# A change to a kernel

A Trainium2 kernel in raw Bass. Each change is traced through the code before it is run; then its result is given, and at the end why.

## The inputs

From the reference program:

~~~python
kernel_name = 'mk_seq_preln_d1_jaxref_r4_775e1c'
~~~

The reference program's inputs, by name, type and shape:

~~~text
L0_attn_x: float32 [16, 512, 256]
L0_attn_alpha: float32 []
L0_attn_Wq: float32 [256, 256]
L0_attn_bq: float32 [256]
L0_attn_Wk: float32 [256, 256]
L0_attn_bk: float32 [256]
L0_attn_Wv: float32 [256, 256]
L0_attn_bv: float32 [256]
L0_attn_W_o: float32 [16, 16, 16]
L0_attn_Wfc: float32 [256, 256]
L0_attn_bfc: float32 [256]
L0_ffn_W1: float32 [8, 256, 512]
L0_ffn_b1: float32 [8, 512]
L0_ffn_W3: float32 [8, 256, 512]
L0_ffn_b3: float32 [8, 512]
L0_ffn_W2: float32 [8, 512, 256]
L0_ffn_b2: float32 [8, 256]
L0_ffn_Wg: float32 [256, 8]
L0_ffn_bg: float32 [8]
L0_ffn_Wf: float32 [256, 256]
L0_ffn_bf: float32 [256]
~~~

## The kernel

This version passes the check below. Parts that the changes do not touch are left out, as marked.

~~~python
import numpy as np
import concourse.bass as bass
from concourse import mybir
from contextlib import ExitStack
F32 = mybir.dt.float32
F16 = mybir.dt.float16
BF16 = mybir.dt.bfloat16
I32 = mybir.dt.int32
U32 = mybir.dt.uint32
U16 = mybir.dt.uint16
ALU = mybir.AluOpType
ACT = mybir.ActivationFunctionType
AX = mybir.AxisListType
P = 128
B, S, D, H, HD = 16, 512, 256, 16, 16
MAX_W, MIN_W = 120, 24
HALF_MAX = MAX_W // 2
NT = S // P
NC = D // P
PAIRS = H // 2
Q = 64
NK = S // Q
ROUNDS = 2 * NK
WIN = Q + 2 * HALF_MAX
MAX_LEAD = 3
VALUE_LAG = 2
HELD = 6
EPS = 1e-5
NE, HID, TOPK = 8, 512, 2
FT = 256
NB = FT // P
MIN_TILES = 2
FILL = MIN_TILES * FT
FILL_ROWS = 512
FILLS = FILL // FILL_ROWS
KC = HID // P
TOKENS = B * S
REGION = TOKENS + FILL
META = 6
M_TOKEN, M_GATE, M_SECOND = 0, 2, 4
USED = 4
ROW = 2 * D + META
NOWHERE = 1 << 20
NEG = -1e30
BOUND = 1.01 * float(np.sqrt(D * P))
W_TINY = 2.0 ** -30
X_SCALE = 2.0 ** 10
W_TOP = 2.0 ** 14
QK_TOP = 2.0 ** 11
M_SCALE = 2.0 ** 14
M_WQ, M_WK, M_WV, M_BQ, M_BK = range(5)
M_EB = 5
N_MAG = M_EB + 2 * NE
N_MATS, MAT = 3, NC * HID
assert MAT == KC * D
def window(k):
    lo, hi = max(0, Q * k - HALF_MAX), min(S, Q * k + Q + HALF_MAX)
    return lo, hi, lo - (Q * k - HALF_MAX)
def exists(b):
    return 0 <= b < B
def wait(eng, sem, value):
    if value <= 0:
        return
    eng.wait_ge(sem, value)
def after(eng, sem, value):
    if isinstance(value, int) and value <= 0:
        return
    eng.wait_ge(sem, value)
LEAD_BATCHES = 2
# ... lines 70 to 78 stand in the diff
    for b in range(LEAD_BATCHES):
        order.extend(("T", b, c) for c in range(NC))
        order.extend(("QK", b, k) for k in range(4))
    for i in range(FIRST_STEP, LAST_STEP + 1):
        for n in sorted(JOB_SLOTS):
            stage, ahead, k = JOB_SLOTS[n]
            if exists(i + ahead):
                order.append((stage, i + ahead, k))
    return {job: n for n, job in enumerate(order)}
JOBS = shared_bank_jobs()
def job(stage, b, k):
    n = JOBS[(stage, b, k)]
    return n % 2, n // 2, n // 2 + 1
def filled(eng, s_full, stage, b, k):
    if exists(b):
        bank, _, value = job(stage, b, k)
        eng.wait_ge(s_full[bank], value)
def taken(eng, s_free, stage, b, k):
    if exists(b):
        bank, _, value = job(stage, b, k)
        eng.wait_ge(s_free[bank], value)
def max_round(i, n):
    r = ROUNDS * (i + 1) + n + MAX_LEAD
    return r if MAX_LEAD <= r < ROUNDS * B else None
def value_round(i, n):
    r = ROUNDS * i + n - VALUE_LAG
    return r if 0 <= r < ROUNDS * B else None
def loaded_expert(i):
    return (i + 1) // 2 if i % 2 and 0 <= (i + 1) // 2 < NE else None
def split_expert(i):
    return i // 2 if i % 2 == 0 and 0 <= i // 2 < NE else None
def stored_expert(i):
    return (i - 1) // 2 if i % 2 and 0 <= (i - 1) // 2 < NE else None
T_COUNT, T_FIRST, T_FILL, T_LAST = range(4)
def fill(nc, sp, io, kept, e, s_fill):
    at = sp.value_load(kept["table"][0:1, T_FILL, e:e + 1], min_val=e * REGION, max_val=e * REGION + TOKENS)
    for part in range(FILLS):
        sp.dma_start(io["routed"][bass.ds(at + part * FILL_ROWS, FILL_ROWS), :].rearrange("(p b) r -> p b r", p=P), kept["fill_rows"][:]).then_inc(s_fill, 16)
def build_setup(nc, io, keep):
    with ExitStack() as ctx:
        def sb(name, shape, dt=F32):
            return ctx.enter_context(nc.sbuf_tensor(name, shape, dt))
        def sem(name):
            return ctx.enter_context(nc.semaphore(name))
        w_in = {n: sb(f"w_in_{n}", [P, NC, D]) for n in ("q", "k", "v")}
        wfc = sb("wfc", [P, NC, D])
        wo_blocks = sb("wo_blocks", [P, NC, P])
        b_cols = sb("b_cols", [P, 2 * NC])
        mag = sb("mag", [P, N_MAG])
        mag_all = sb("mag_all", [P, N_MAG])
        mag_pow = sb("mag_pow", [P, N_MAG])
# ... lines 130 to 388 left out
def build_attention(nc, io, keep):
    with ExitStack() as ctx:
# ... lines 391 to 398 left out
        x2 = sb("x2_sb", [P, NT, D])
# ... lines 400 to 417 left out
        st2 = sb("st2", [P, NT, 6])
# ... lines 419 to 453 left out
        s_stack = [[sem(f"s_stack{gk}{p}") for p in range(2)] for gk in range(2)]
# ... lines 455 to 473 left out
        def _(sp):
            def after_round(i, n):
                if exists(i):
# ... lines 477 to 487 left out
            def stack(b, gk, w):
                dst = (qs, ks)[w][b % 2]
                wait(sp, s_st, ROUNDS * (b - 2) + NK * gk + NK)
                sp.wait_ge(s_stage[w], 16 * STAGE_DMAS * (b + 1))
                for e in range(2):
                    src = qk_dram[b % 2, w, gk, e].rearrange("r (d h s) t -> (r d) h (s t)", d=HD, h=2)
                    sp.dma_start(dst[Q * e:Q * e + 3 * HD, :, :].rearrange("p (h g s) t -> p g h (s t)", h=2, g=2)[:, gk],
                                 src).then_inc(s_stack[gk][b % 2], 16)
# ... lines 496 to 504 left out
            def store_max(b):
                taken(sp, s_free, "M", b, 0)
# ... lines 507 to 511 left out
            def store(b):
                sp.wait_ge(s_xo, b + 1)
                for t in range(NT):
                    sp.dma_start(io["out"][b, P * t:P * t + P, :], x2[:, t, :]).then_inc(s_x2st, 16)
            load_x(0)
            load_x(1)
            for b in range(LEAD_BATCHES):
# ... lines 519 to 521 left out
                for gk in range(2):
                    for w in range(2):
                        stack(b, gk, w)
            for i in STEPS:
# ... lines 526 to 531 left out
                if exists(i + 2) and i > FIRST_STEP:
                    after_round(i, 2)
                    stage(i + 2, 1)
                if exists(i + 5):
# ... lines 536 to 539 left out
                if exists(i + 2) and i > FIRST_STEP:
                    for w in range(2):
                        stack(i + 2, 0, w)
                if exists(i + 3):
                    stage(i + 3, 0)
                if exists(i + 1):
                    store_max(i + 1)
                if exists(i - 1):
# ... lines 548 to 558 left out
        def _(pool):
# ... lines 560 to 567 left out
            def split_qk(b, k):
                taken(pool, s_free, "QK", b, k)
                nc.gpsimd.tensor_tensor(qk_lo[:, k, :], qf[:, k, :], qk_hi[:, k, :], ALU.subtract).then_inc(s_qk, 1)
# ... lines 571 to 576 left out
                pool.drain()
                nc.gpsimd.tensor_scalar(keep["token"][:], keep["token"][:], float(S), 0.0, ALU.add, ALU.add)
                pool.drain()
            def scatter(b, j):
                if j == 0:
                    pool.wait_ge(s_placed, b + 1)
                if j:
                    words = rows[b % 3][:, :, 2 * D:ROW]
                    pool.wait_ge(s_scat[b % 3], 128 * (b // 3) + 64)
                    nc.gpsimd.tensor_copy(words[:, :, M_GATE:M_GATE + 2].bitcast(F32)[:, :, 0],
                                          words[:, :, M_SECOND:M_SECOND + 2].bitcast(F32)[:, :, 0])
                    pool.drain()
                for t in range(NT):
                    nc.gpsimd.indirect_dma_start(out=io["routed"], out_offset=bass.IndirectOffsetOnAxis(
                        ap=slots[b % 3][:, j, t:t + 1], axis=0), in_=rows[b % 3][:, t, :].bitcast(U16), in_offset=None).then_inc(s_scat[b % 3], 16)
            def all_magnitudes(e):
                pool.wait_ge(s_wsum, e + 1)
                nc.gpsimd.tensor_tensor(w_all[:], w_sum[:], keep["half"][:], ALU.pow).then_inc(s_wall, 1)
            def low_weights(e, k):
                pool.wait_ge(s_whi, 3 * e + k + 1)
                nc.gpsimd.tensor_tensor(w_lo[:, k, :], w_mat[:, k, :], w_hi[:, k, :], ALU.subtract).then_inc(s_wlo, 1)
            def residual_bias(b):
                pool.wait_ge(s_xn, b + 1)
                nc.gpsimd.tensor_tensor(xt[b % HELD][:], xt[b % HELD][:], keep["bfc_row"][:, None, :].to_broadcast([P, NT, D]), ALU.add).then_inc(s_res, 1)
            def second_norm(b):
                pool.wait_ge(s_mv2, b + 1)
                rstd(var2, rs2).then_inc(s_rs2, 1)
            def low_rows(b):
                pool.wait_ge(s_hi2, b + 1)
                nc.gpsimd.tensor_tensor(rows[b % 3][:, :, D:2 * D], x2n[:], rows[b % 3][:, :, 0:D], ALU.subtract).then_inc(s_lo2, 1)
            for b in range(LEAD_BATCHES):
                norm(b)
                for k in range(4):
                    split_qk(b, k)
            norm(2)
            for i in STEPS:
                if exists(i - 2):
                    low_rows(i - 2)
                if split_expert(i) is not None:
                    all_magnitudes(split_expert(i))
                if stored_expert(i) is not None:
                    low_weights(stored_expert(i), 2)
                if exists(i - 3) and i - 3 < PROMPT:
                    scatter(i - 3, 0)
                if exists(i + 3):
                    split_qk(i + 3, 0)
                if exists(i - 1):
                    second_norm(i - 1)
                if exists(i - 2):
                    note(i - 2)
                if exists(i):
# ... lines 628 to 638 stand in the diff
                    for j in range(TOPK):
                        scatter(i - 2, j)
                if split_expert(i) is not None:
                    low_weights(split_expert(i), 0)
                    low_weights(split_expert(i), 1)
            for p in range(3):
                pool.wait_ge(s_scat[p], 16 * TOPK * NT * len(range(p, B, 3)))
        @block.scalar
        def _(act):
            def norm(b):
                act.wait_ge(s_rs1, b + 1)
                filled(act, s_full, "T", b - 1, 1)
                for t in range(NT):
                    last = nc.scalar.activation(xn[:, t, :], xt[b % HELD][:, t, :], ACT.Identity, bias=shift1[:, t:t + 1], scale=rs1[:, t:t + 1])
                last.then_inc(s_xn, 1)
            def transposed_hi(b, c):
                if c == 0:
                    filled(act, s_full, "V", b - 2, 1)
                bank, _, full = job("T", b, c)
                act.wait_ge(s_full[bank], full)
                nc.scalar.activation(xh[b % 2][:, c, :], p_sh[:, bank, :], ACT.Copy).then_inc(s_xh, 1)
            def scaled_qk(b, k):
                bank, _, full = job("QK", b, k)
                wait(act, s_qk, 4 * b + k - 3)
                wait(act, s_stage[k // 2], 16 * STAGE_DMAS * b)
                act.wait_ge(s_full[bank], full)
                nc.scalar.activation(qf[:, k, :], p_sh[:, bank, :], ACT.Identity, bias=keep["qk_bias"][:, k:k + 1],
                                     scale=unscale[:, k // 2:k // 2 + 1])
                nc.scalar.activation(qk_hi[:, k, :], p_sh[:, bank, :], ACT.Identity, bias=keep["qk_bias"][:, k:k + 1],
                                     scale=unscale[:, k // 2:k // 2 + 1]).then_inc(s_free[bank], 1)
            def scaled_values(b, k):
                if k == 0:
                    wait(act, s_pv, ROUNDS * (b - 2))
                bank, _, full = job("V", b, k)
                act.wait_ge(s_full[bank], full)
                nc.scalar.activation(v[b % 3][:, 4 * k:4 * k + 4, :, 0:HD].rearrange("p j u d -> p (j u) d"),
                                     p_sh[:, bank, :].rearrange("p (n d) -> p n d", d=HD), ACT.Copy, scale=unscale[:, 2:3]).then_inc(s_free[bank], 1)
            def exps(b, n):
                r = ROUNDS * b + n
                lo, hi, _ = window(n % NK)
                act.wait_ge(s_st, r + 1)
                wait(act, s_pv, r - 2)
                nc.scalar.activation(probs[r % 3][:, :, 0:hi - lo].rearrange("p (e s) w -> p e s w", e=2),
                                     p_exp[:, :, 0:2 * WIN].rearrange("p e (s w) -> p e s w", s=2)[:, :, :, 0:hi - lo],
                                     ACT.Exp, scale=unscale[:, 3:4]).then_inc(s_pr, 1)
            def maxima(b):
                bank, _, full = job("M", b, 0)
                act.wait_ge(s_full[bank], full)
                wait(act, s_mrow, 16 * MROW_DMAS * b)
                nc.scalar.activation(m_rows[:], p_sh[0:Q, bank, 0:P], ACT.Copy, scale=-1.0 / M_SCALE).then_inc(s_free[bank], 1)
            def gate_operand(b, c):
                bank, _, full = job("G", b, c)
                act.wait_ge(s_full[bank], full)
                nc.scalar.activation(xt2[:, c, :], p_sh[:, bank, :], ACT.Copy).then_inc(s_free[bank], 1)
            def logit_rows(b):
                bank, _, full = job("G", b, 2)
                act.wait_ge(s_full[bank], full)
                nc.scalar.activation(lg_rows[:], p_sh[:, bank, 0:P], ACT.Copy).then_inc(s_free[bank], 1)
            def high_rows(b):
                act.wait_ge(s_x2n, b + 1)
                wait(act, s_scat[b % 3], 128 * (b // 3))
                nc.scalar.activation(rows[b % 3][:, :, 0:D], x2n[:], ACT.Copy).then_inc(s_hi2, 1)
            def load_weights(e, k):
                if k == 0:
                    wait(act, s_wlo, 3 * e)
                for c in range(NC):
                    if k < 2:
                        act.dma_start(w_mat[:, k, HID * c:HID * c + HID], io[("W1", "W3")[k]][e, P * c:P * c + P, :]).then_inc(s_wld, 16)
                    else:
                        act.dma_start(w_mat[:, k, HID * c:HID * c + HID], io["w2f"][e, :, HID * c:HID * c + HID]).then_inc(s_wld, 16)
            def spread_magnitudes(e, k):
                if k == 0:
                    act.wait_ge(s_wmag, 3 * e + 3)
                    act.dma_start(mag_dram[e], w_mag[:]).then_inc(s_magw, 16)
                else:
                    act.wait_ge(s_magw, 16 * e + 16)
                    wait(act, s_wsum, e)
                    act.dma_start(w_rows[:], mag_dram[e].rearrange("(a q) k -> a q k", a=1).to_broadcast([P, P, N_MATS])).then_inc(s_magr, 16)
            def squares(e, k):
                if k == 0:
                    act.wait_ge(s_wld, 96 * e + 96)
                    wait(act, s_wst, 16 * (2 * N_MATS + 1) * e)
                nc.scalar.activation(w_hi[:, k, :], w_mat[:, k, :], ACT.Square, accum_out=w_mag[:, k:k + 1]).then_inc(s_wmag, 1)
            def scaled_weights(e, k):
                act.drain()
                if k == 0:
                    act.wait_ge(s_winv, e + 1)
                nc.scalar.activation(w_mat[:, k, :], w_mat[:, k, :], ACT.Copy, scale=w_inv[:, k:k + 1])
                act.drain()
                nc.scalar.activation(w_hi[:, k, :], w_mat[:, k, :], ACT.Copy).then_inc(s_whi, 1)
            def gate_exp(b):
                act.wait_ge(s_lg, b + 1)
                nc.scalar.activation(ge[:], lg[:], ACT.Exp).then_inc(s_ge, 1)
            for b in range(LEAD_BATCHES):
                norm(b)
                for c in range(NC):
                    transposed_hi(b, c)
                for k in range(4):
                    scaled_qk(b, k)
            for i in STEPS:
# ... lines 739 to 744 stand in the diff
                        if n in (0, 1):
                            scaled_values(i + 1, n)
                        if n == 13:
                            maxima(i + 1)
                    if exists(i + 3):
                        if n in (2, 3):
# ... lines 751 to 759 stand in the diff
                        if n == 11:
                            high_rows(i - 1)
                        if n == 14:
                            logit_rows(i - 1)
                    if loaded_expert(i) is not None:
                        if n in (4, 6, 10):
                            load_weights(loaded_expert(i), (4, 6, 10).index(n))
                        if n in (13, 14, 15):
                            squares(loaded_expert(i), n - 13)
                    if split_expert(i) is not None:
                        if n in (0, 2):
                            spread_magnitudes(split_expert(i), n // 2)
                        if n in (10, 13, 14):
                            scaled_weights(split_expert(i), (10, 13, 14).index(n))
        @block.vector
        def _(dve):
            def over_experts(x):
                return x[:, :, None].to_broadcast([P, NT, NE])
            def part_stats(x, st, tiles):
                for t in tiles:
                    nc.vector.bn_stats(st[:, t, :], x[:, t, :])
            def stats(st, mv, var, s_mv):
                dve.drain()
                for t in range(NT):
                    nc.vector.bn_aggr(mv[:, t, :], st[:, t, :])
                dve.drain()
                nc.vector.tensor_scalar(var[:], mv[:, :, 1], EPS, X_SCALE ** -2, ALU.add, ALU.mult).then_inc(s_mv, 1)
            def normalise(dst, x, mv, rs):
                for t in range(NT):
                    last = nc.vector.tensor_scalar(dst[:, t, :], x[:, t, :], mv[:, t, 0:1], rs[:, t:t + 1], ALU.subtract, ALU.mult)
                return last
            def first_stats(b):
                dve.drain()
                for t in range(NT):
                    nc.vector.bn_aggr(mv1[:, t, :], st1[:, t, :])
                dve.drain()
                wait(dve, s_rs1, b)
                nc.vector.tensor_scalar(less1[:], mv1[:, :, 0], -1.0, None, ALU.mult)
                nc.vector.tensor_scalar(var1[:], mv1[:, :, 1], EPS, X_SCALE ** -2, ALU.add, ALU.mult).then_inc(s_mv1, 1)
            def norm_part_stats(b, tiles):
                dve.wait_ge(s_x[b % HELD], 16 * NT * (b // HELD + 1))
                part_stats(xt[b % HELD], st1, tiles)
            def transposed_lo(b, c):
                bank, _, _ = job("T", b, c)
                dve.wait_ge(s_xh, 2 * b + c + 1)
                nc.vector.tensor_tensor(xl[b % 2][:, c, :], p_sh[:, bank, :], xh[b % 2][:, c, :],
                                        ALU.subtract).then_inc(s_free[bank], 1)
            def magnitudes(e):
                dve.wait_ge(s_magr, 16 * e + 16)
                nc.vector.tensor_reduce(out=w_sum[:], in_=w_rows[:].rearrange("p q k -> p k q"), axis=AX.X, op=ALU.max).then_inc(s_wsum, 1)
            def weight_scales(e):
                dve.wait_ge(s_wall, e + 1)
                nc.vector.tensor_scalar(w_inv[:], w_all[:], W_TINY, None, ALU.max)
                dve.drain()
                nc.vector.tensor_scalar(w_inv[:].bitcast(U32), w_inv[:].bitcast(U32), 0x7F800000, None, ALU.bitwise_and)
                dve.drain()
                nc.vector.reciprocal(w_inv[:], w_inv[:])
                dve.drain()
                nc.vector.tensor_scalar(w_inv[:], w_inv[:], W_TOP, None, ALU.mult).then_inc(s_winv, 1)
            def row_max(r):
                b, gk, k = r // ROUNDS, r % ROUNDS // NK, r % NK
                lo, hi, _ = window(k)
                if r % ROUNDS == 0:
                    filled(dve, s_full, "M", b - 2, 0)
                dve.wait_ge(s_sc, r + 1)
                maxes = mx[:, b % 2, 0:Q].rearrange("p (e s k) -> p e s k", e=2, k=NK)[:, :, 2 * gk:2 * gk + 2, k]
                nc.vector.tensor_reduce(out=maxes, in_=p_max[:, :, 0:2 * WIN].rearrange("p e (s w) -> p e s w", s=2)[:, :, :, 0:hi - lo],
                                        axis=AX.X, op=ALU.max).then_inc(s_mx, 1)
            def take_out(b, gk):
                if gk == 0:
                    filled(dve, s_full, "D", b - 1, 1)
                dve.wait_ge(s_pv, ROUNDS * b + NK * gk + NK)
                for half in range(2):
                    nc.vector.transpose(out_t[:, half, :], p_out[:, half, :]).then_inc(s_taken, 1)
            def divide(b, gk):
                dve.drain()
                blocks = out_t[:].rearrange("p h (c r) -> p h c r", r=32)
                nc.vector.reciprocal(sums[:], blocks[:, :, :, HD])
# ... lines 838 to 843 stand in the diff
                if k == 0:
                    dve.wait_ge(s_res, b + 1)
                    wait(dve, s_x2st, 16 * NT * b)
                bank, _, full = job("D", b, k)
                dve.wait_ge(s_full[bank], full)
                nc.vector.tensor_tensor(x2[:, 2 * k:2 * k + 2, :], p_sh[:, bank, :].rearrange("p (t d) -> p t d", t=2),
                                        xt[b % HELD][:, 2 * k:2 * k + 2, :], ALU.add).then_inc(s_free[bank], 1)
            def second_norm(b):
                dve.wait_ge(s_rs2, b + 1)
                filled(dve, s_full, "G", b - 1, 1)
                wait(dve, s_lo2, b)
                normalise(x2n, x2, mv2, rs2).then_inc(s_x2n, 1)
            def residual_out(b):
                dve.drain()
                nc.vector.tensor_tensor(x2[:], x2[:], keep["bf_row"][:, None, :].to_broadcast([P, NT, D]), ALU.add).then_inc(s_xo, 1)
            def logits(b):
                bank, _, full = job("G", b, 3)
                dve.wait_ge(s_full[bank], full)
                nc.vector.scalar_tensor_tensor(lg[:], p_sh[:, bank, 0:P].rearrange("p (t e) -> p t e", t=NT)[:, :, 0:NE], 1.0 / X_SCALE,
                                               keep["bg_row"][:, None, :].to_broadcast([P, NT, NE]), ALU.mult, ALU.add).then_inc(s_free[bank], 1)
                dve.drain()
                nc.vector.tensor_reduce(out=gm[:], in_=lg[:], axis=AX.X, op=ALU.max)
                dve.drain()
                nc.vector.tensor_tensor(lg[:], lg[:], over_experts(gm), ALU.subtract).then_inc(s_lg, 1)
            def softmax_gates(b):
                dve.wait_ge(s_ge, b + 1)
                nc.vector.tensor_reduce(out=gs[:], in_=ge[:], axis=AX.X, op=ALU.add)
                dve.drain()
                nc.vector.reciprocal(gs[:], gs[:])
                dve.drain()
                nc.vector.tensor_tensor(gates[:], ge[:], over_experts(gs), ALU.mult)
            def choose(b, j):
                dve.drain()
                if j == 0:
                    wait(dve, s_noted, b)
                nc.vector.tensor_reduce(out=gw[j][:], in_=gates[:], axis=AX.X, op=ALU.max)
                dve.drain()
                nc.vector.tensor_tensor(one[j][:], gates[:], over_experts(gw[j]), ALU.is_ge)
                dve.drain()
                nc.vector.tensor_tensor(pick[:], one[j][:], keep["expert_row"][:, None, :].to_broadcast([P, NT, NE]), ALU.mult)
                dve.drain()
                nc.vector.tensor_reduce(out=first[j][:], in_=pick[:], axis=AX.X, op=ALU.max)
                dve.drain()
                nc.vector.tensor_tensor(one[j][:], pick[:], over_experts(first[j]), ALU.is_equal)
                dve.drain()
                if j == 0:
                    nc.vector.scalar_tensor_tensor(gates[:], one[0][:], -2.0, gates[:], ALU.mult, ALU.add)
                else:
                    nc.vector.tensor_tensor(chosen[:], one[0][:], one[1][:], ALU.add).then_inc(s_ch, 1)
            def place(b):
                bank, _, full = job("R", b, 0)
# ... lines 895 to 913 left out
                nc.vector.tensor_tensor(fill_f[:], runs[:], keep["region_row"][:], ALU.subtract)
                nc.vector.tensor_copy(table[:, T_FILL, :], runs[:])
                dve.drain()
                nc.vector.tensor_scalar(cnt_i[:], fill_f[:], float(FT - 1), None, ALU.add)
                dve.drain()
                nc.vector.tensor_scalar(cnt_i[:], cnt_i[:], FT.bit_length() - 1, None, ALU.logical_shift_right)
                dve.drain()
                nc.vector.tensor_scalar(cnt_f[:], cnt_i[:], float(MIN_TILES), None, ALU.max)
                dve.drain()
                nc.vector.tensor_copy(table[:, T_COUNT, :], cnt_f[:])
                for e in range(NE):
                    nc.vector.tensor_tensor(first_f[:, e + 1:e + 2], first_f[:, e:e + 1], cnt_f[:, e:e + 1], ALU.add)
                    dve.drain()
                nc.vector.tensor_scalar(table[:, T_LAST, :], first_f[:, 1:NE + 1], -1.0, None, ALU.add)
                nc.vector.tensor_copy(table[:, T_FIRST, :], first_f[:, 0:NE]).then_inc(s_tab, 1)
            def expert_scales():
                dve.wait_ge(s_mags, 48)
                nc.vector.tensor_scalar(mags[:], mags[:], W_TINY, None, ALU.max)
                dve.drain()
                nc.vector.tensor_scalar(w_pow[:].bitcast(U32), mags[:].bitcast(U32), 0x7F800000, None, ALU.bitwise_and)
                for k in range(2):
                    nc.vector.scalar_tensor_tensor(bound[:, k, :], mags[:, :, k], BOUND, keep["b_mag"][:, k, :], ALU.mult, ALU.add)
                dve.drain()
                nc.vector.tensor_tensor(bound[:, 0, :], bound[:, 0, :], bound[:, 1, :], ALU.mult)
                for k in range(2):
                    nc.vector.tensor_scalar(keep["undo13"][:, k, :], w_pow[:, :, k], 1.0 / (W_TOP * X_SCALE), None, ALU.mult)
                dve.drain()
                nc.vector.tensor_scalar(bound[:, 0, :].bitcast(U32), bound[:, 0, :].bitcast(U32), 0x7F800000, None, ALU.bitwise_and)
                dve.drain()
                nc.vector.reciprocal(keep["h_scale"][:], bound[:, 0, :])
                nc.vector.scalar_tensor_tensor(keep["undo2"][:], w_pow[:, :, 2], 1.0 / (W_TOP * W_TOP), bound[:, 0, :], ALU.mult, ALU.mult)
                dve.drain()
                nc.vector.tensor_scalar(keep["h_scale"][:], keep["h_scale"][:], W_TOP, None, ALU.mult)
                def over_parts(x):
                    return x[:, :, None].to_broadcast([P, NE, KC])
                nc.vector.tensor_tensor(keep["undo"][:], keep["undo13"][:, 0, :], keep["undo13"][:, 1, :], ALU.mult)
                nc.vector.tensor_tensor(keep["b13"][:, 0], keep["b13"][:, 0], over_parts(keep["undo13"][:, 1, :]), ALU.mult)
                nc.vector.reciprocal(keep["redo3"][:], keep["undo13"][:, 1, :])
                dve.drain()
                nc.vector.tensor_tensor(keep["b13"][:, 1], keep["b13"][:, 1], over_parts(keep["redo3"]), ALU.mult)
            for b in range(LEAD_BATCHES):
                norm_part_stats(b, range(NT))
                first_stats(b)
                for c in range(NC):
                    transposed_lo(b, c)
            norm_part_stats(2, range(NT))
            first_stats(2)
            for r in range(MAX_LEAD):
                row_max(r)
            for i in STEPS:
                for n in range(ROUNDS):
                    r = max_round(i, n)
                    if r is not None:
                        row_max(r)
                    if exists(i + 3):
                        if n in (3, 4):
                            transposed_lo(i + 3, n - 3)
# ... lines 971 to 1002 stand in the diff
                            magnitudes(split_expert(i))
                        if n == 8:
                            weight_scales(split_expert(i))
# ... lines 1006 to 1012 stand in the diff
            dve.drain()
        @block.tensor
        def _(pe):
            def shared(stage, b, k):
                bank, free, _ = job(stage, b, k)
                wait(pe, s_free[bank], free)
                return bank
            def transposes(stage, b, c, src, ready):
                bank = shared(stage, b, c)
                if c == 0:
                    pe.wait_ge(ready, b + 1)
                for t in range(NT):
                    last = nc.tensor.transpose(p_sh[:, bank, P * t:P * t + P], src[:, t, P * c:P * c + P], keep["ident"][:])
                last.then_inc(s_full[bank], 1)
            def project(b, k):
                n, m = "qk"[k // 2], k % 2
                bank = shared("QK", b, k)
                if k == 0:
                    for c in range(NC):
                        taken(pe, s_free, "T", b, c)
                terms = [(keep[f"w{n}_hi"], xh), (keep[f"w{n}_hi"], xl), (keep[f"w{n}_lo"], xh)]
                for j, (w, x) in enumerate(terms):
                    for c in range(NC):
                        last = nc.tensor.matmul(p_sh[:, bank, :], w[:, c, P * m:P * m + P], x[b % 2][:, c, :],
                                                start=(j == 0 and c == 0), stop=(j == 2 and c == NC - 1))
                last.then_inc(s_full[bank], 1)
            def values(b, k):
                terms = [(xh, keep["wv_hi"]), (xh, keep["wv_lo"]), (xl, keep["wv_hi"])]
                bank = shared("V", b, k)
                for j in range(4):
                    q0 = Q * (4 * k + j)
                    for term, (x, w) in enumerate(terms):
                        for c in range(NC):
                            for half in range(2):
                                last = nc.tensor.matmul(p_sh[Q * half:Q * half + Q, bank, P * j:P * j + P], x[b % 2][:, c, q0:q0 + Q],
                                                        w[:, c, P * half:P * half + P], start=(term == 0 and c == 0),
                                                        stop=(term == 2 and c == NC - 1), tile_position=(0, Q * half), skip_group_check=True)
                last.then_inc(s_full[bank], 1)
            def masked_scores(scores, n, left, right, depth):
                gk, k = n // NK, n % NK
                lo, hi, off = window(k)
                for e in range(2):
                    for half in range(2):
                        out = scores[Q * half:Q * half + Q, e, 0:2 * WIN].rearrange("p (s w) -> p s w", s=2)[:, :, 0:hi - lo]
                        nc.tensor.matmul(out, keep["ident_bf"][Q * e:Q * e + Q, Q * e:Q * e + Q],
                                         keep["mask"][Q * e:Q * e + Q, None, off:off + hi - lo].to_broadcast([Q, 2, hi - lo]), start=True,
                                         stop=False, tile_position=(Q * e, Q * half), skip_group_check=True)
                for s in range(2):
                    for e in range(2):
                        for half in range(2):
                            pr, rows_of = HALF * half + 2 * gk + s, slice(Q * e, Q * e + depth)
# ... lines 1064 to 1078 left out
            def weigh_values(r):
                b, gk, k = r // ROUNDS, r % ROUNDS // NK, r % NK
# ... lines 1081 to 1084 left out
                if k == 0:
                    wait(pe, s_taken, 2 * (2 * b + gk))
                pe.wait_ge(s_pr, r + 1)
                for g in range(4):
                    for half in range(2):
                        rows_of = slice(Q * half, Q * half + Q)
                        last = nc.tensor.matmul(p_out[32 * g:32 * g + 32, half, lo:hi], v[b % 3][rows_of, k, 4 * gk + g, :],
# ... lines 1092 to 1094 left out
            def transpose_max(b):
                bank = shared("M", b, 0)
# ... lines 1097 to 1107 left out
            def gate_logits(b):
                bank = shared("G", b, 2)
                for c in range(NC):
                    taken(pe, s_free, "G", b, c)
                for c in range(NC):
                    for t in range(NT):
                        last = nc.tensor.matmul(p_sh[GW * t:GW * t + GW, bank, 0:P], keep["wg"][:, c, :], xt2[:, c, P * t:P * t + P],
                                                start=(c == 0), stop=(c == NC - 1), tile_position=(0, GW * t), skip_group_check=True)
                last.then_inc(s_full[bank], 1)
            def turn_logits(b):
                bank = shared("G", b, 3)
                taken(pe, s_free, "G", b, 2)
                nc.tensor.transpose(p_sh[:, bank, 0:P], lg_rows[:], keep["ident"][:]).then_inc(s_full[bank], 1)
            def rank(b):
                bank = shared("R", b, 0)
                pe.wait_ge(s_ch, b + 1)
                flat = chosen[:].rearrange("p t e -> p (t e)")
                for t in range(NT):
                    nc.tensor.matmul(p_sh[:, bank, NT * NE:NT * NE + NE], keep["ones_bf"][:], chosen[:, t, :], start=(t == 0), stop=(t == NT - 1))
                for shift in range(1, NT):
                    nc.tensor.matmul(p_sh[:, bank, NE * shift:NE * NT], keep["ones_bf"][:], flat[:, 0:NE * (NT - shift)], start=(shift == 1), stop=False,
                                     skip_group_check=True)
                nc.tensor.matmul(p_sh[:, bank, 0:NT * NE], keep["before_bf"][:], flat, start=False, stop=True,
                                 skip_group_check=True).then_inc(s_full[bank], 1)
            for b in range(LEAD_BATCHES):
                for c in range(NC):
                    transposes("T", b, c, xn, s_xn)
                for k in range(4):
                    project(b, k)
            for r in range(MAX_LEAD):
                score_for_max(r)
            for i in STEPS:
                for n in range(ROUNDS):
                    r = max_round(i, n)
                    if r is not None:
                        score_for_max(r)
                    if exists(i):
                        score_for_exp(i, n)
                    r = value_round(i, n)
                    if r is not None:
                        weigh_values(r)
                    if exists(i + 1):
                        if n in (0, 1):
                            values(i + 1, n)
                        if n == 13:
                            transpose_max(i + 1)
                    if exists(i + 3):
                        if n in (2, 3):
                            transposes("T", i + 3, n - 2, xn, s_xn)
                        if n in QK_SLOTS:
                            project(i + 3, QK_SLOTS.index(n))
                    if exists(i - 1):
                        if n in (4, 5):
                            output(i - 1, n - 4)
                        if n in (10, 11):
                            transposes("G", i - 1, n - 10, x2n, s_x2n)
                        if n == 14:
# ... lines 1165 to 1171 stand in the diff
        return ctx.enter_context(nc.sbuf_tensor(name, shape, dt))
    keep = {"ident": sb("ident", [P, P]), "ident_h": sb("ident_h", [P, P], F16), "bf_row": sb("bf_row", [P, D]),
            "runs": sb("runs", [P, NE]), "expert_row": sb("expert_row", [P, NE])}
    return keep
def build_attention_kept(nc, ctx, keep):
    def sb(name, shape, dt=F32):
        return ctx.enter_context(nc.sbuf_tensor(name, shape, dt))
    for n in ("q", "k", "v"):
        keep[f"w{n}_hi"] = sb(f"w{n}_hi", [P, NC, D], F16)
        keep[f"w{n}_lo"] = sb(f"w{n}_lo", [P, NC, D], F16)
    keep["wc"] = sb("wc", [P, NC, D])
    keep["wg"] = sb("wg", [P, NC, GW])
    keep["bg_row"] = sb("bg_row", [P, 8])
    keep["bfc_row"] = sb("bfc_row", [P, D])
    keep["before_bf"] = sb("before_bf", [P, P], BF16)
    keep["ones_bf"] = sb("ones_bf", [P, P], BF16)
    keep["token"] = sb("token", [P, NT])
    keep["region_row"] = sb("region_row", [P, NE])
    keep["ident_bf"] = sb("ident_bf", [P, P], BF16)
    keep["mask"] = sb("mask", [P, WIN], BF16)
    keep["neg_half"] = sb("neg_half", [P, NT])
    keep["half"] = sb("half", [P, N_MATS])
    keep["unscale"] = sb("unscale", [P, 4])
    keep["qk_bias"] = sb("qk_bias", [P, 2 * NC])
    keep["qs"] = [sb(f"qs{p}", [P, PAIRS, S], F16) for p in range(2)]
    keep["ks"] = [sb(f"ks{p}", [P, PAIRS, S], F16) for p in range(2)]
    keep["v"] = [sb(f"v{p}", [P, NK, H // 2, 2 * HD]) for p in range(3)]
    keep["mx"] = sb("mx", [P, 2, P])
def build_experts(nc, io, kept):
    with ExitStack() as ctx:
        def sb(name, shape, dt=F32):
            return ctx.enter_context(nc.sbuf_tensor(name, shape, dt))
        def pb(name, shape, dt=F32):
            return ctx.enter_context(nc.psum_tensor(name, shape, dt))
        def sem(name):
            return ctx.enter_context(nc.semaphore(name))
        w = [kept["w_first"]] + [[sb(f"w_{n}{e}", [P, N_MATS, MAT], F16) for n in ("hi", "lo")] for e in range(1, NE)]
        columns, opener = sb("columns", [P, 2, NC, FT], U16), sb("opener", [1, 2], U16)
        words = sb("words", [P, NB, USED], U16)
        tokens, tick = sb("tokens", [P, NB, 2], U16), sb("tick", [P, NB + 1])
        xt = sb("xt_parts", [P, 2, NC, FT], F16)
        t1 = [sb(f"t1_{m}", [P, FT]) for m in range(KC)]
        t3 = [sb(f"t3_{q}", [P, 2, FT]) for q in range(2)]
        hf = [sb(f"hf_{q}", [P, 2, FT]) for q in range(2)]
        h = [sb(f"h_{n}", [P, KC, FT], F16) for n in ("hi", "lo")]
        y = sb("y", [P, NB, D])
        yw = sb("yw", [P, NB, D])
        p_h = pb("p_h", [P, KC, 2, FT])
        p_y = pb("p_y", [P, NB, D])
        s_w = [sem(f"s_w{e}") for e in range(NE)]
        s_fill, s_rows, s_words, s_tc = sem("s_fill"), sem("s_rows"), sem("s_words"), sem("s_tc")
# ... lines 1223 to 1463 left out
~~~

## The check

Each version is built for the chip and then run in the instruction-level simulator with its race detector on. The run must end, and the outputs must be finite and agree with the reference within bounds. A version can fail by a data race, a semaphore race, a deadlock, NaN or inf, wrong values, a read of memory that it has not written, or a refusal by the build. The simulator fills memory that was never written with NaN and refuses most reads of bytes that still belong to an earlier tile. The race detector takes semaphore waits and drains, with what follows from them, as order. Queue order serves between TensorE's matmuls and transposes, except in the row-tile case below; on another engine it does not order a compute instruction's write after an earlier compute instruction's read, whatever the distance. It also counts as data races, when nothing orders them, two engines on one PSUM bank and 32-partition quadrant, reads included; two matmuls from different row tiles of one tiling mode into one bank and quadrant; and two Pool instructions in which different Q7 cores both read or both write the same 16 partitions, the cores being counted from each operand's start partition. A wait on an engine's compute instruction covers its earlier compute instructions. Most reads of SBUF or PSUM bytes last written under another tensor's name are refused, padding included.

## Change 1, to the kernel above

~~~diff
--- before.py
+++ after.py
@@ -70,9 +70,9 @@
 FIRST_STEP, LAST_STEP = -1, B + 1
 PROMPT = B - 3
 JOB_SLOTS = {0: ("V", 1, 0), 1: ("V", 1, 1), 2: ("T", 3, 0), 3: ("T", 3, 1), 4: ("D", -1, 0), 5: ("D", -1, 1), 6: ("QK", 3, 0),
-             7: ("R", -2, 0), 8: ("QK", 3, 1), 9: ("QK", 3, 2), 10: ("G", -1, 0), 11: ("G", -1, 1), 12: ("QK", 3, 3), 13: ("M", 1, 0),
+             7: ("QK", 3, 1), 8: ("QK", 3, 2), 9: ("QK", 3, 3), 10: ("G", -1, 0), 11: ("G", -1, 1), 12: ("R", -2, 0), 13: ("M", 1, 0),
              14: ("G", -1, 2), 15: ("G", -1, 3)}
-QK_SLOTS = (6, 8, 9, 12)
+QK_SLOTS = (6, 7, 8, 9)
 GW = 32
 def shared_bank_jobs():
     order = []
@@ -628,11 +628,10 @@
                     residual_bias(i)
                 if exists(i + 3):
                     split_qk(i + 3, 1)
+                    split_qk(i + 3, 2)
+                    split_qk(i + 3, 3)
                 if exists(i + 4):
                     norm(i + 4)
-                if exists(i + 3):
-                    split_qk(i + 3, 2)
-                    split_qk(i + 3, 3)
                 if exists(i - 3) and i - 3 < PROMPT:
                     scatter(i - 3, 1)
                 if exists(i - 2) and i - 2 >= PROMPT:
@@ -739,6 +738,8 @@
                 for n in range(ROUNDS):
                     if exists(i):
                         exps(i, n)
+                    if exists(i - 2) and n == 0:
+                        gate_exp(i - 2)
                     if exists(i + 3) and n == 0:
                         norm(i + 3)
                     if exists(i + 1):
@@ -751,9 +752,6 @@
                             transposed_hi(i + 3, n - 2)
                         if n in QK_SLOTS:
                             scaled_qk(i + 3, QK_SLOTS.index(n))
-                    if exists(i - 2):
-                        if n == 1:
-                            gate_exp(i - 2)
                     if exists(i - 1):
                         if n in (10, 11):
                             gate_operand(i - 1, n - 10)
@@ -838,6 +836,7 @@
                 dve.drain()
                 nc.vector.tensor_tensor(att_t[:].rearrange("p (c h d) -> p h c d", h=2, d=HD), blocks[:, :, :, 0:HD],
                                         sums[:, :, :, None].to_broadcast([P, 2, S // 32, HD]), ALU.mult)
+            def turn_back(b, gk):
                 dve.drain()
                 nc.vector.transpose(att[:, gk, :], att_t[:]).then_inc(s_att, 1)
             def residual(b, k):
@@ -971,32 +970,38 @@
                     if exists(i - 2):
                         if n == 0:
                             logits(i - 2)
-                        if n == 2:
+                        if n == 1:
                             softmax_gates(i - 2)
-                        if n in (3, 4):
-                            choose(i - 2, n - 3)
+                        if n in (4, 5):
+                            choose(i - 2, n - 4)
                     if exists(i - 1):
                         if n == 1:
                             take_out(i - 1, 1)
                         if n == 2:
                             divide(i - 1, 1)
+                        if n == 3:
+                            turn_back(i - 1, 1)
                         if n in (5, 6):
                             residual(i - 1, n - 5)
+                        if n == 6:
+                            part_stats(x2, st2, range(2))
                         if n == 7:
                             dve.drain()
-                            part_stats(x2, st2, range(NT))
+                            part_stats(x2, st2, range(2, NT))
                             stats(st2, mv2, var2, s_mv2)
                     if exists(i):
                         if n == 9:
                             take_out(i, 0)
                         if n == 10:
                             divide(i, 0)
+                        if n == 11:
+                            turn_back(i, 0)
                     if exists(i - 1):
                         if n == 9:
                             second_norm(i - 1)
                         if n == 11:
                             residual_out(i - 1)
-                    if exists(i - 2) and n == 8:
+                    if exists(i - 2) and n == 13:
                         place(i - 2)
                     if split_expert(i) is not None:
                         if n == 5:
@@ -1006,7 +1011,7 @@
                     if exists(i + 4):
                         if n in (11, 12):
                             norm_part_stats(i + 4, range(2 * (n - 11), 2 * (n - 11) + 2))
-                        if n == 13:
+                        if n == 14:
                             first_stats(i + 4)
             expert_tables()
             expert_scales()
@@ -1165,7 +1170,7 @@
                             gate_logits(i - 1)
                         if n == 15:
                             turn_logits(i - 1)
-                    if exists(i - 2) and n == 7:
+                    if exists(i - 2) and n == 12:
                         rank(i - 2)
 def build_kept(nc, ctx):
     def sb(name, shape, dt=F32):
~~~

### Trace

1. Hunks in order.
- `JOB_SLOTS`, `QK_SLOTS`: QK jobs move to slots 6, 7, 8, 9 and R to slot 12; `p_sh` banks, `s_full`, `s_free`.
- Pool: `split_qk(i+3, 2)` and `(i+3, 3)` go before `norm(i+4)`; `qk_lo`, `s_qk`, `s_rs1`.
- ACT: `gate_exp(i-2)` moves from n=1 to n=0, right after `exps`; `ge`, `s_ge`.
- `divide` is split; `turn_back` does the drain and the transpose `att_t` to `att`, with `s_att`.
- DVE loop: `softmax_gates` n=2 to 1; `choose` n=3,4 to 4,5; `turn_back` at n=3 and 11; `part_stats(x2, st2, range(2))` at n=6, `range(2, NT)` at 7; `place` n=8 to 13.
- `first_stats(i+4)` n=13 to 14.
- PE: `rank` n=7 to 12.

2. Job order. The PE loop issues V 0,1; T 2,3; D 4,5; QK 6 to 9; G 10,11; R 12; M 13; G 14,15, one job per slot. `shared_bank_jobs` sorts by the same slot numbers, so issue order and job number agree. In a full middle step, 16 jobs mean that slot parity differs from the bank only by a constant offset. R at 12 is released by `place` on DVE at n=13, and G2 at PE n=14 waits for that. QK0 needs D0 freed (DVE n=5), QK1 needs D1 (DVE n=6), QK2 needs QK0 (ACT n=6), QK3 needs QK1 (ACT n=7), and G0 needs QK2 (ACT n=8). Each release is in an earlier slot of its engine, so no cycle shows.

3. Can two increments of one `s_free[bank]` be unordered? Job n starts only after `wait(pe, s_free[bank], free)` with free = n // 2, so all earlier jobs of that bank have already been released. The increments stay in sequence.

4. Pool. From `split_qk(i+3,0)` on, its order is now `split_qk(i+3,0)`, `second_norm(i-1)`, `note(i-2)`, `residual_bias(i)`, splits 1 to 3, `norm(i+4)`, the later scatters, `low_weights`. `second_norm` needs `s_mv2` (DVE n=7), and DVE n=9 waits for `s_rs2`; ahead of it in Pool stands QK0, taken by ACT at n=6. Splits 2 and 3 need ACT n=8 and 9. `norm(i+4)` presumably needs `first_stats` at n=14 (its body is left out), and its user is ACT at the next step's n=0. Moving the splits ahead removes a dependence instead of adding one.
The `scatter(i-2, 0)` calls of the tail (i >= 15) wait for `s_placed` from n=13. `split_expert` stops at i=14, so no weight work stands behind them.

5. ACT stage waits. `scaled_qk(i+3, 2)` at n=8 waits for `s_stage[1]` of batch i+2, which SP issues after `after_round(i, 2)`. That body is left out; on its name it concerns round 2, well before n=8.

6. `gate_exp`. At n=0 DVE runs `logits(i-2)`, whose job G3 was issued at n=15 of the previous step; its last instruction increments `s_lg`. ACT waits for `s_lg`, and DVE n=1 waits for `s_ge`. Is `ge` overwritten while the previous `softmax_gates` still reads it? That read precedes the instruction that increments `s_lg` and has drains behind it. `gates` and `gs` are rewritten after the drains inside `logits`. Ordered.

7. `divide` and `turn_back`. `divide(i-1,1)` at n=2 writes `att_t`; `turn_back` at n=3 begins with `dve.drain()`. The next `divide`, at n=10, begins with a drain as well, which orders the rewriting of `att_t` behind the transpose read. `take_out(i,0)` at n=9 rewrites `out_t` after the drains of n=3 and n=7. PE `output(i-1, 0)` at n=4 needs `att` from DVE n=3, which is earlier. `att` half 0 for batch i is written at n=11, after `residual(i-1, 1)` saw D1 full.

8. `choose` at n=4,5 and `place` at n=13. `chosen` for batch i-2 is complete at n=5, and `rank` at PE n=12 waits for `s_ch`. `place` waits for R; the next write of `chosen` is at n=5 of the next step, behind it. `one` and `first` are likewise untouched until then.

9. `norm_part_stats` runs at 11 and 12 and writes `st1`; `first_stats` at 14 opens with a drain. No new gap there.

10. Split `part_stats`. Step i=1 is the first with batch 0. At n=5, `residual(0, 0)` writes x2[:, 0:2, :] and increments `s_free` of D0's bank. At n=6, `residual(0, 1)` writes x2[:, 2:4, :], and then `part_stats(x2, st2, range(2))` reads x2[:, 0, :] and x2[:, 1, :]. Previously every `bn_stats` stood behind the `dve.drain()` at n=7. What orders the write of n=5 before the read of n=6?
- A drain? After `residual(0,0)`, n=5 has only `magnitudes` in steps with a split expert, a wait and a reduce. At n=6 stand `row_max`, `residual(0,1)` and `bn_stats`. `transposed_lo` is at 3,4, and `choose`, which has drains, now ends at n=5 ahead of `residual` in the loop body. None.
- The wait in `residual(0,1)` on `s_full` of D1? PE issues D1 at n=5 on the other bank; its `shared` wait concerns job D1-2, which is T1, not D0. It does not cover `residual(0,0)`.
- The wait in `row_max` on `s_sc`? At PE n=6 `score_for_max` precedes `project`, and only `project(3+i, 0)` waits for D0's release. An `s_mx` wait in the score code can cover at most `row_max` of n=5, which DVE issues before `residual(0,0)`. Part of that score code is left out; the printed PE loop puts the D0 wait after it.
- `magnitudes` waits for `s_magr`, from a DMA chain unrelated to D0.
So no path leads back to the write.

11. Does VectorE's queue close it? In the Trainium skill's VectorE page, the pipeline flush between instructions is not a visibility fence: a same-engine read after write needs a semaphore. The same page measured that one intervening operation removed the stale read, and here there are at least two (`row_max`, `residual(0,1)`). Real data might therefore be right, but the check counts semaphore waits and drains as order, and this pair has neither. Program distance is not a listed order for it.

12. Does the second half suffer? x2[:, 2:4] is read at n=7 behind the drain, and `stats` drains again before `bn_aggr` of `st2`. Only tiles 0 and 1 are exposed.

13. Weighing. The job renumbering, the Pool order, the gate chain and the transpose split all close. The pair `residual(b,0)` write and `bn_stats` read of x2[:, 0:2, :] recurs for every batch, first at i=1, on every schedule. The forecast is a data race on `x2`; the remaining doubt is whether the detector lets intervening Vector instructions order a read after a write.

Verdict before the run: it fails with a data race (chance of passing: 24 in 100).

### Result

The version failed with a data race.

~~~text
RaceCondition: Single-core race (core 0)
READ(x2_sb) without proper synchronization with prior op WRITE(x2_sb) which is DVE instruction #181, but this READ is only synchronized with DVE instructions through #180.
Prior Instruction I-4283 : DVE TensorTensor wait:S[s_full0]>=18 out=[dt.float32@x2_sb_set:[[1024, 128], [1, 512]]] in=[dt.float32@p_sh_set:[[1024, 128], [1, 512]], dt.float32@x_in0_set:[[1024, 128], [1, 512]]] op=AluOpType.add  update:S[s_free0]++1
Current Instruction I-4288 : DVE BNStats out=[dt.float32@st2_set:[[24, 128], [1, 6]]] in=[dt.float32@x2_sb_set:[[1024, 128], [1, 256]]] 
~~~

## Trying a fix

Step 10 found this. Counting jobs, `D` of batch 0 is job 34, bank 0, value 18: the WRITE, #181 (I-4283), is `residual(0, 0)`. The READ, I-4288, is a `bn_stats` of `part_stats(x2, st2, range(2))`, synchronized only through #180. A drain directly before it supplies the order.

~~~diff
--- before.py
+++ after.py
@@ -985,4 +985,5 @@
                             residual(i - 1, n - 5)
                         if n == 6:
+                            dve.drain()
                             part_stats(x2, st2, range(2))
                         if n == 7:
~~~

The new drain stands after both `residual` calls and before the first read of `x2`, so tiles 0 and 1 are covered; the drains at n=7 still cover `st2` and the other tiles. It adds no semaphore wait, so no cycle, and takes no space. The remaining risk is a second fault that this stop hid, such as in the moved `place` or in the Pool `norm`, whose bodies are partly left out. The printed orders close, so a pass is likely. Chance of passing: 86 in 100.

The patched version passed the check.

The run confirms that this drain closes the reported race and that no further fault stops the check; the version was not run on a chip. It cures the fault and keeps the split. It orders more than the reported pair: the drain also waits for `residual(i-1, 1)`, whose tiles this read does not use. For `x2` the drain at n=7 is now redundant. No run tested the other hunks alone.

## Why change 1 failed

The deciding rule is the check's: semaphore waits and drains, with what follows from them, are order, and intervening Vector instructions are not. In the starting kernel the `dve.drain()` at n=7 stood before every `bn_stats` on `x2`.

Chip harm is unclear. The Trainium skill's VectorE page denies that the pipeline flush makes such a read safe, but reports a measurement in which one intervening operation removed the stale read. That is no guarantee.

The trace in hindsight. The forecast was right, by the right cause, and step 10 decided it. Step 8 is false in one detail: "`one` and `first` are likewise untouched until then", where "then" is n=5 of the next step. `choose(i - 2, 0)` already rewrites `one[0]` and `first[0]` at n=4, still after `place` at n=13 of the step before. Step 4 is false where it says that moving the splits ahead "removes a dependence instead of adding one": `norm(i + 4)` now stands behind splits 2 and 3 in Pool's queue. That is harmless here, since those splits need ACT n=8 and 9, while `first_stats(i + 4)` stands at DVE n=14. The failing run settles the doubt of step 13 about the detector. Steps 4, 5 and part of 10 (`norm`, `after_round`, the score code) leaned on left-out bodies. The trace named no second fault, and the patched version showed none.

To carry over. When all or part of a same-engine reader is moved to an earlier slot, check that a drain or a wait covering the writer still stands between them; a drain left at the old place protects only what still stands behind it.
